# A change to a kernel

A Trainium2 kernel in raw Bass. Each change is traced through the code before it is run; then its result is given, and at the end why.

## The inputs

From the reference program:

~~~python
kernel_name = 'mk_gps_d1_gnn_r32_1caf4e'
~~~

The reference program's inputs, by name, type and shape:

~~~text
x: float32 [3125, 256]
src: int32 [50000]
dst: int32 [50000]
edge_attr_128: float32 [50000, 128]
L0_gnn_W_edge: float32 [128, 256]
L0_gnn_b_edge: float32 [256]
L0_gnn_W1: float32 [256, 256]
L0_gnn_b1: float32 [256]
L0_gnn_W2: float32 [256, 256]
L0_gnn_b2: float32 [256]
L0_gnn_eps: float32 []
L0_gnn_gamma: float32 [256]
L0_gnn_beta: float32 [256]
L0_mix_Wq: float32 [256, 256]
L0_mix_Wkv: float32 [512, 256]
L0_mix_Wproj: float32 [256, 256]
L0_mix_bproj: float32 [256]
L0_ffn_Wr: float32 [256, 8]
L0_ffn_br: float32 [8]
L0_ffn_ln_g: float32 [8, 256]
L0_ffn_ln_b: float32 [8, 256]
L0_ffn_W1: float32 [8, 256, 1024]
L0_ffn_b1: float32 [8, 1024]
L0_ffn_W2: float32 [8, 1024, 256]
L0_ffn_b2: float32 [8, 256]
~~~

## The kernel

This version passes the check below. Parts that the changes do not touch are left out, as marked.

~~~python
import concourse.bass as bass
from concourse import mybir
from contextlib import ExitStack
F32 = mybir.dt.float32
F32R = mybir.dt.float32r
I32 = mybir.dt.int32
ALU = mybir.AluOpType
ACT = mybir.ActivationFunctionType
AX = mybir.AxisListType
PE = mybir.EngineType.PE
DVE = mybir.EngineType.DVE
ACT_ENGINE = mybir.EngineType.Activation
POOL = mybir.EngineType.Pool
P = 128
NODES, DIM = 3125, 256
EDGES, EDGE_DIM = 50000, 128
EXPERTS, HIDDEN = 8, 1024
HEAD_DIM = 32
HALVES = DIM // P
TILE = 125
TILES = NODES // TILE
CHUNK_TILES = 5
CHUNKS = TILES // CHUNK_TILES
GT = 6
GROUP = GT * P
GROUPS = -(-EDGES // GROUP)
# ... lines 27 to 32 left out
WINDOW = P
# ... lines 34 to 36 left out
NODES_PAD = COLS * COL_CHUNKS
# ... lines 38 to 44 left out
W_PIECE = 512
RAWS = 3
# ... lines 47 to 53 stand in the diff
DMA_ROWS = 112
assert GROUPS % 2 == 0 and SLOTS <= LIST and YS == TOKS and MAIN % TOKS == 0 and MAIN % 2 == 0 and CHUNKS % 2 == 1 and 2 * (TILES + COL_CHUNKS) + 2 == GROUPS == SPLITS + 2
class Chain:
    def __init__(self, eng, sem, base=0):
        self.eng, self.sem, self.base, self.n = eng, sem, base, 0
# ... lines 59 to 62 left out
def build(nc, a, out):
    with ExitStack() as ctx:
        def sb(name, shape, dt=F32):
            return ctx.enter_context(nc.sbuf_tensor(name, shape, dt))
        def sem(name):
            return ctx.enter_context(nc.semaphore(name))
        node_table = nc.dram_tensor("node_table", [NODES, DIM], F32).ap()
# ... lines 70 to 75 left out
        qT = sb("qT", [P, HALVES, NODES_PAD])
        xs = sb("xs", [P, TILES, DIM])
        work_offset = next_offset()
        work = sb("work", [P, 9216])
        wts_offset = next_offset()
        wts = sb("wts", [P, 10752])
        def view(t, lo, *dims):
            n = 1
            for d in dims:
                n *= d
            v = t[:, lo:lo + n]
            if len(dims) == 2:
                v = v.rearrange("p (a b) -> p a b", b=dims[1])
            if len(dims) == 3:
                v = v.rearrange("p (a b c) -> p a b c", b=dims[1], c=dims[2])
            return v
        ea = view(work, 0, 2, GT, EDGE_DIM)
        xg_work = view(work, 1536, 2, GT, DIM)
# ... lines 94 to 101 stand in the diff
        xnT = view(work, 5120, 4 * CHUNK_TILES, TILE).rearrange("p (u t h) c -> p u t h c", u=2, h=HALVES)
        ob = view(work, 6400, 2, 2 * CHUNK_TILES, P)
        oa = view(work, 0, 2, 2 * CHUNK_TILES, P)
        rt = view(work, 0, 6, TILES, EXPERTS)
        oh = work[:, 5120:5120 + 4 * CHUNK_TILES * LIST].rearrange("p (u s t c) -> p u s t c", u=2, s=2, t=CHUNK_TILES)
        tok = view(work, 0, TOKS, DIM)
# ... lines 108 to 121 left out
        agg = view(wts, 5120, DIM)
        early = wts[:, 5376:]
        dst_i = early[0:GROUPS, 0:GROUP].bitcast(I32)
        dst_f = early[0:GROUPS, 768:768 + GROUP]
# ... lines 126 to 131 stand in the diff
        srcT = sb("srcT", [P, GROUPS, GT], I32)
        idx_cur = sb("idx_cur", [P, GT], I32)
        base_row = sb("base_row", [1, P], I32)
        miss_i = sb("miss_i", [1, 1], I32)
        gstat = sb("gstat", [GROUPS, 4])
        w_edge = sb("w_edge", [P, DIM])
        eaT = sb("eaT", [P, 2, GT, P])
        w1 = sb("w1", [P, HALVES, DIM])
        w2 = sb("w2", [P, HALVES, DIM])
        wqT = sb("wqT", [P, HALVES, DIM])
# ... lines 142 to 147 stand in the diff
        B1, B2, GAMMA, BETA, BPROJ = range(5)
        eps1 = sb("eps1", [P, 1])
        tiny = sb("tiny", [P, 1])
        ln_g = sb("ln_g", [P, EXPERTS, HALVES])
        ln_b = sb("ln_b", [P, EXPERTS, HALVES])
        iota_i = sb("iota_i", [P, P], I32)
        iota_f = sb("iota_f", [P, P])
        part_i = sb("part_i", [P, 1], I32)
        part_f = sb("part_f", [P, 1])
        ident = sb("ident", [P, P])
        below = sb("below", [P, P])
        ones = sb("ones", [P, P])
# ... lines 160 to 166 stand in the diff
        eq = sb("eq", [P, HALVES, TILE])
        rq = sb("rq", [P, HALVES, TILE])
# ... lines 169 to 181 left out
        tokid = sb("tokid", [P, TILES])
        tokid_i = sb("tokid_i", [P, TILES], I32)
# ... lines 184 to 188 left out
        first_i = sb("first_i", [1, EXPERTS], I32)
        more_i = sb("more_i", [1, 1], I32)
        tokc = sb("tokc", [P, TOKS], I32)
        rowc = sb("rowc", [P, 2], I32)
        banks = ctx.enter_context(nc.psum_tensor("banks", [P, 8 * 512], F32))
# ... lines 194 to 202 stand in the diff
        pool_passed = sem("pool_passed")
        consts_made = sem("consts_made")
# ... lines 205 to 207 left out
        var_ready = sem("var_ready")
        sd_ready = sem("sd_ready")
# ... lines 210 to 216 stand in the diff
        ids_T = sem("ids_T")
        ids_used = sem("ids_used")
        tables_ready = sem("tables_ready")
        wT_ready = sem("wT_ready")
        wT_copied = sem("wT_copied")
# ... lines 222 to 226 left out
        eaT_ps = sem("eaT_ps")
# ... lines 228 to 231 left out
        onehot_ready = sem("onehot_ready")
        agg_ready = sem("agg_ready")
# ... lines 234 to 240 stand in the diff
        mx_k = sem("mx_k")
        mx_q = sem("mx_q")
        mx_q_out = sem("mx_q_out")
# ... lines 244 to 327 left out
        def node_rows(dram, sbuf, c):
            d = dram[bass.ds(c * CHUNK_TILES * TILE, CHUNK_TILES * TILE), :].rearrange("(t p) d -> p t d", p=TILE)
            return [(d[0:DMA_ROWS], sbuf[0:DMA_ROWS]), (d[DMA_ROWS:TILE], sbuf[DMA_ROWS:TILE])]
# ... lines 331 to 344 left out
        def transpose_edges(pe, n, r, u, fresh=False):
            pe.wait_ge(ea_in[u], 16 * (r + 1))
            if not fresh:
                pe.wait_ge(eaT_ready, n)
            for j in range(GT):
                last = nc.tensor.transpose(bank[j // 3][:, (j % 3) * P:(j % 3 + 1) * P], ea[:, u, j], ident[:])
            return last
# ... lines 352 to 381 left out
        def copy_edges(act, n, u, fresh, alone=0):
# ... lines 383 to 385 left out
            nc.scalar.copy(eaT[:, u].rearrange("p (b k) c -> p b (k c)", b=2), eaT_out).then_inc(eaT_ready, 1)
# ... lines 387 to 395 left out
        def add_nodes(dve, n, r, b, u):
            for q in range(PAIRS):
                dve.wait_ge(e_ready, PAIRS * n + q + 1)
                dve.wait_ge(xg_in[b][q], 32 * (r + 1))
                nc.vector.tensor_tensor(msg[:, u, 2 * q:2 * q + 2],
                                        bank[2 + q][:].rearrange("p (k c) -> p k c", k=2),
                                        xg[b][:, 2 * q:2 * q + 2], ALU.add).then_inc(sums_done, 1)
        def add_window(dve, n, start, mixed, fresh=False):
# ... lines 404 to 406 left out
            dve.wait_ge(mx_h, mixed)
            w = hT[:, :, bass.ds(start, WINDOW)]
            nc.vector.tensor_tensor(w, bank[5][:, DIM:2 * DIM].rearrange("p (h c) -> p h c", h=HALVES),
                                    w, ALU.add).then_inc(agg_read, 1)
        def mixed_by(n):
            return min(TILES, n // 2 + 1)
# ... lines 413 to 428 left out
        def store_split(sp, i):
            e, lo = i // W_PIECES, i % W_PIECES * W_PIECE
            sp.wait_ge(raw_low, i + 1)
            sp.dma_start(split_table[e, :, lo:lo + W_PIECE], raw_hi[i % RAWS][:].bitcast(F32)).then_inc(split_stored[i % RAWS], 16)
            sp.dma_start(split_table[e, :, W_COLS + lo:W_COLS + lo + W_PIECE], raw_lo[i % RAWS][:].bitcast(F32)).then_inc(split_stored[i % RAWS], 16)
        def round_high(act, i):
# ... lines 435 to 437 left out
            nc.scalar.copy(raw_hi[i % RAWS][:], raw[i % RAWS]).then_inc(raw_high, 1)
# ... lines 439 to 446 left out
        def load_biases(sp, e):
            sp.dma_start(bias[:, e % 2, 0:HIDDEN], a["L0_ffn_b1"][e].partition_broadcast(P)).then_inc(bias_in[e % 2], 16)
            sp.dma_start(bias[:, e % 2, HIDDEN:HIDDEN + DIM], a["L0_ffn_b2"][e].partition_broadcast(P)).then_inc(bias_in[e % 2], 16)
        @block.sync
        def _(sp):
            def load_x(c):
                for d, s in node_rows(a["x"], xs[:, c * CHUNK_TILES:(c + 1) * CHUNK_TILES], c):
                    sp.dma_start(s, d).then_inc(x_in[c], 16)
            load_x(0)
            sp.wait_ge(ids_memset, 2)
            for name, t in (("dst", dst_i), ("src", src_i)):
                v = a[name]
                full = (GROUPS - 1) * GROUP
                sp.dma_start(t[0:GROUPS - 1], v[0:full].rearrange("(g e) -> g e", e=GROUP)).then_inc(ids_in, 16)
                sp.dma_start(t[GROUPS - 1:GROUPS, 0:TAIL], v[full:EDGES].unsqueeze(0)).then_inc(ids_in, 16)
            for c in range(1, CHUNKS):
# ... lines 463 to 490 stand in the diff
                    load_raw(sp, n - 3)
                c = n - 2 * TILES - 1
                if 0 <= c < CHUNKS:
                    for d, s in node_rows(a["x"], xs[:, c * CHUNK_TILES:(c + 1) * CHUNK_TILES], c):
                        sp.dma_start(s, d).then_inc(x_again, 16)
            load_tail(sp, GROUPS - 1, 1, 0)
            for i in range(GROUPS - 4, SPLITS):
# ... lines 498 to 504 stand in the diff
                    n0 = (w + 1) * GROUPS
                    with sp.Fori(0, GROUPS - 1) as g:
# ... lines 507 to 525 left out
            sp.wait_ge(y_sum, CHUNKS)
# ... lines 527 to 530 left out
            for e in range(EXPERTS):
                if e == 1:
                    sp.wait_ge(x1_stats, CHUNKS)
                    sp.wait_ge(tk_ready, CHUNKS)
                    sp.wait_ge(x1_stored, 32 * CHUNKS)
# ... lines 536 to 553 left out
        def _(pool):
            step = Chain(pool, pool_chain)
            nc.gpsimd.iota(iota_i[:], pattern=[[1, P]], base=0, channel_multiplier=0).then_inc(consts_made, 1)
            nc.gpsimd.iota(part_i[:], pattern=[[1, 1]], base=0, channel_multiplier=1).then_inc(consts_made, 1)
            nc.gpsimd.iota(tokid_i[:], pattern=[[TILE, TILES]], base=0, channel_multiplier=1).then_inc(consts_made, 1)
            step(nc.gpsimd.memset(ident[:], 0.0))
            nc.gpsimd.affine_select(out=ident[:], in_=ident[:], compare_op=ALU.not_equal, fill=1.0, base=0,
                                    pattern=[[-1, P]], channel_multiplier=1).then_inc(consts_made, 1)
            nc.gpsimd.memset(ones[:], 1.0).then_inc(consts_made, 1)
            step(nc.gpsimd.memset(below[:], 1.0))
            nc.gpsimd.affine_select(out=below[:], in_=below[:], compare_op=ALU.is_gt, fill=0.0, base=0,
                                    pattern=[[1, P]], channel_multiplier=-1).then_inc(consts_made, 1)
            step(nc.gpsimd.memset(blocks[:], 0.0))
# ... lines 567 to 587 stand in the diff
                if n >= NB:
                    pool.wait_ge(sums_done, PAIRS * (n - NB + 1))
                for j in range(GT):
# ... lines 591 to 596 stand in the diff
                    with pool.Fori(0, GROUPS) as g:
                        m = w * GROUPS + g
# ... lines 599 to 611 left out
            def add_attention(c, u):
                pool.wait_ge(y_relu, 2 * c + 2)
                nc.gpsimd.tensor_tensor(y_cur[:, u], y_cur[:, u], qT[:, :, bass.ds(c * (CHUNK_TILES * TILE), CHUNK_TILES * TILE)],
                                        ALU.add).then_inc(y_sum, 1)
            for c in range(CHUNKS):
                add_attention(c, c % 2)
            def weigh_slots(c, u, fresh):
                if not fresh:
                    pool.wait_ge(list_step, c - 1)
                ts_ = bass.ds(c * CHUNK_TILES, CHUNK_TILES)
# ... lines 622 to 630 left out
            for u in range(2):
                pool.wait_ge(tk_stored[u], 32 * ((CHUNKS + 1 - u) // 2))
            pool.wait_ge(x1_stored, 32 * CHUNKS)
# ... lines 634 to 644 left out
            def put(j, u, b, fresh=False):
# ... lines 646 to 651 left out
                pool.indirect_dma_start(out=out, out_offset=bass.IndirectOffsetOnAxis(ap=rowc[:, u:u + 1], axis=0),
                                        in_=ys[:, b], in_offset=None, bounds_check=NODES - 1, oob_is_err=False,
                                        compute_op=ALU.add).then_inc(acc_in, 16)
# ... lines 655 to 671 left out
                    put(MAIN + k, k % 2, k)
            with pool.Else():
# ... lines 674 to 726 stand in the diff
                for h in range(HALVES):
                    last = nc.tensor.matmul(bank[7][:, h * (P + 2):h * (P + 2) + P + 1], k_t[0:TILE, h * P:(h + 1) * P],
# ... lines 729 to 731 left out
            def context_transpose():
                pe.wait_ge(ctx_masked, 4)
                pe.wait_ge(mx_q_out, 2 * TILES)
# ... lines 735 to 754 left out
            def attn_out(c):
# ... lines 756 to 759 left out
                for o in range(HALVES):
                    for h in range(HALVES):
# ... lines 762 to 768 stand in the diff
                if n + 1 < GROUPS:
                    transpose_group(n + 1)
# ... lines 771 to 791 left out
            with pe.If(again > 0):
# ... lines 793 to 797 left out
                with pe.Fori(0, WINDOWS) as w:
                    with pe.Fori(0, GROUPS) as g:
                        n = (w + 1) * GROUPS + g
                        transpose_edges(pe, n, n - GROUPS + GROUPS // 2, 0).then_inc(eaT_ps, 1)
# ... lines 802 to 968 left out
        def _(act):
            loads = [
                (w_natural[:, 0:2], a["L0_mix_Wq"].rearrange("(r p) c -> p r c", p=P)),
                (w_natural[:, 2:6], a["L0_mix_Wkv"].rearrange("(r p) c -> p r c", p=P)),
                (w_natural[:, 6:8], a["L0_mix_Wproj"].rearrange("(r p) c -> p r c", p=P)),
# ... lines 974 to 1003 stand in the diff
                    act.wait_ge(mx_k, t)
                    act.wait_ge(mx_ctx, t)
                nc.scalar.activation(ek[0:TILE], bank[6][0:TILE, 0:DIM], ACT.Exp).then_inc(mx_kv_out, 1)
                nc.scalar.activation(rk[0:TILE], bank[6][0:TILE, 0:DIM], ACT.Relu).then_inc(mx_kv_out, 1)
                nc.scalar.copy(v_t[0:TILE, :, 0:P], bank[6][0:TILE, DIM:2 * DIM].rearrange("p (h c) -> p h c", h=HALVES)
                               ).then_inc(mx_kv_out, 1)
            def mix_q(t):
                act.wait_ge(mx_q, t + 1)
                if t >= 1:
                    act.wait_ge(mx_qT, t)
                nc.scalar.activation(eq[:], by_half(bank[6]), ACT.Exp).then_inc(mx_q_out, 1)
                nc.scalar.activation(rq[:], by_half(bank[6]), ACT.Relu).then_inc(mx_q_out, 1)
# ... lines 1016 to 1019 left out
            def copy_attn_w():
                act.wait_ge(aw_ps, 1)
                nc.scalar.copy(attn_w[:], bank[7][:].rearrange("p (h c) -> p h c", h=2)).then_inc(aw_ready, 1)
# ... lines 1023 to 1029 left out
            def attn_bias(c):
                for o in range(HALVES):
                    act.wait_ge(ao_ps, 2 * c + o + 1)
                    nc.scalar.activation(qT[:, o, c * COLS:(c + 1) * COLS], bank[6 + o][:, 0:COLS], ACT.Identity,
# ... lines 1034 to 1041 stand in the diff
                    copy_group(n + 1)
                if 1 <= n <= 2 * TILES:
                    if n % 2 == 1:
                        mix_kv(n // 2)
# ... lines 1046 to 1051 stand in the diff
                if n > DEN0 and (n - DEN0 - 1) % 2 == 0 and (n - DEN0 - 1) // 2 < COL_CHUNKS:
                    attn_den((n - DEN0 - 1) // 2)
# ... lines 1054 to 1096 left out
            nc.scalar.activation(bns[:, 1], bns[:, 0], ACT.Sqrt).then_inc(bn_sd, 1)
# ... lines 1098 to 1104 left out
            def normalise(c, r, u, fresh):
                ts_ = bass.ds(c * CHUNK_TILES, CHUNK_TILES)
                act.wait_ge(l2_var, c + 1)
                nc.scalar.activation(ln[0:TILE, 6:8, ts_], ln[0:TILE, 2:4, ts_], ACT.Sqrt).then_inc(l2_sd, 1)
# ... lines 1109 to 1138 left out
            act.wait_ge(tk_ready, CHUNKS)
# ... lines 1140 to 1152 left out
            def slot_high(j, u, fresh):
# ... lines 1154 to 1156 left out
                nc.scalar.copy(xeT_hi[:, u], xeT[:, u]).then_inc(xe_hi, 1)
# ... lines 1158 to 1189 left out
        def _(dve):
            step = Chain(dve, dve_chain)
            def moments_to_ln(chain, t, n):
                s = st[0:TILE, bass.ds(t, n)].rearrange("p t s -> p s t")
                L = ln[0:TILE, :, bass.ds(t, n)]
                chain(nc.vector.tensor_tensor(L[:, 0], s[:, 1], s[:, 4], ALU.subtract))
                chain(nc.vector.tensor_tensor(L[:, 1], s[:, 1], s[:, 4], ALU.add))
                chain(nc.vector.tensor_tensor(L[:, 0], L[:, 0], L[:, 0], ALU.mult))
                chain(nc.vector.tensor_tensor(L[:, 2], s[:, 2], s[:, 5], ALU.add))
                chain(nc.vector.scalar_tensor_tensor(out=L[:, 2], in0=L[:, 2], scalar=4.0 / DIM, in1=L[:, 0],
                                                     op0=ALU.mult, op1=ALU.add))
# ... lines 1201 to 1264 stand in the diff
                if t >= 1:
                    dve.wait_ge(mx_ctx, t)
                nc.vector.scalar_tensor_tensor(out=k_t[0:TILE], in0=ek[0:TILE], scalar=1.0, in1=rk[0:TILE],
                                               op0=ALU.min, op1=ALU.add).then_inc(mx_k, 1)
            def mix_q(t):
                dve.wait_ge(mx_q_out, 2 * t + 2)
                nc.vector.scalar_tensor_tensor(out=qT[:, :, t * TILE:(t + 1) * TILE], in0=eq[:], scalar=1.0, in1=rq[:],
                                               op0=ALU.min, op1=ALU.add).then_inc(mx_qT, 1)
            def mask_context():
                dve.wait_ge(mx_ctx, TILES)
                for h in range(HALVES):
                    c = bank[7][:, h * (P + 2):h * (P + 2) + P + 1]
                    nc.vector.tensor_tensor(ctx_m[:, h], c[:, 0:P], blocks[:], ALU.mult).then_inc(ctx_masked, 1)
                    nc.vector.tensor_scalar(ksum_m[:, h], blocks[:], c[:, P:P + 1], None, ALU.mult
                                            ).then_inc(ctx_masked, 1)
            def attn_inverse(c, k):
# ... lines 1281 to 1283 left out
                nc.vector.reciprocal(d, d).then_inc(den_inv, 1)
            def attn_norm(c):
# ... lines 1286 to 1288 left out
                nc.vector.scalar_tensor_tensor(out=qn, in0=dinv[:, c % 2], scalar=1e6,
                                               in1=qT[:, :, c * COLS:(c + 1) * COLS],
                                               op0=ALU.min, op1=ALU.mult).then_inc(qn_ready, 1)
# ... lines 1292 to 1327 left out
            with dve.If(again > 0):
                nc.vector.tensor_scalar(rel, rel, float(WINDOW), None, ALU.is_ge).then_inc(pass_tables, 1)
                dve.wait_ge(pass_tables, 1)
                nc.vector.scalar_tensor_tensor(out=rel, in0=dst_f, scalar=float(4 * FAR), in1=rel,
                                               op0=ALU.add, op1=ALU.mult).then_inc(pass_tables, 1)
                dve.wait_ge(pass_tables, 2)
                nc.vector.tensor_scalar(rel, rel, float(4 * FAR), None, ALU.subtract).then_inc(pass_tables, 1)
# ... lines 1335 to 1338 left out
                with dve.Fori(0, WINDOWS) as w:
# ... lines 1340 to 1346 left out
                    nc.vector.tensor_scalar(relT[:], relT[:], float(WINDOW), None, ALU.subtract).then_inc(pass_done, 1)
# ... lines 1348 to 1363 left out
            nc.vector.tensor_scalar(bns[:, 0], mv[:, :, 1], LN_EPS, None, ALU.add).then_inc(bn_var, 1)
            dve.wait_ge(bn_sd, 1)
            step(nc.vector.reciprocal(bns[:, 1], bns[:, 1]))
            step(nc.vector.tensor_tensor(bns[:, 2], bns[:, 1], cvec[:, GAMMA], ALU.mult))
# ... lines 1368 to 1373 stand in the diff
                    rows = xs[0:TILE, bass.ds(c * CHUNK_TILES + 2 * b, m)]
                    nc.vector.tensor_tensor(rows, bank[b][0:TILE, 0:m * DIM].rearrange("p (m d) -> p m d", m=m), rows,
                                            ALU.add).then_inc(x1_ready, 1)
# ... lines 1377 to 1383 left out
            def norm_of_rows(c):
                chain = Chain(dve, l2_chain, c * L2_STEPS)
                ts_ = bass.ds(c * CHUNK_TILES, CHUNK_TILES)
# ... lines 1387 to 1391 left out
                nc.vector.tensor_scalar(L[3], L[3], LN_EPS, None, ALU.add).then_inc(l2_var, 1)
# ... lines 1393 to 1395 left out
                nc.vector.scalar_tensor_tensor(out=L[5], in0=L[1], scalar=-0.5, in1=L[4],
                                               op0=ALU.mult, op1=ALU.mult).then_inc(l2_ready, 1)
                assert chain.n == L2_STEPS
            def scale_logits(c):
                dve.wait_ge(tk_lg, c + 1)
                back = ln[0:TILE, 7, bass.ds(c * CHUNK_TILES, CHUNK_TILES)].unsqueeze(2).to_broadcast([TILE, CHUNK_TILES, EXPERTS])
                nc.vector.tensor_tensor(logits[0:TILE, bass.ds(c * CHUNK_TILES, CHUNK_TILES)],
                                        bank[(7, 3)[c % 2]][0:TILE, 0:CHUNK_TILES * EXPERTS].rearrange("p (t e) -> p t e", e=EXPERTS),
                                        back, ALU.mult).then_inc(tk_scaled, 1)
# ... lines 1405 to 1416 left out
            dve.wait_ge(tk_scaled, CHUNKS)
# ... lines 1418 to 1431 left out
            nc.vector.tensor_tensor(R[:, 2], R[:, 0], R[:, 1], ALU.add).then_inc(cnt_ready, 1)
# ... lines 1433 to 1444 left out
            X = ex[0:TILE]
# ... lines 1446 to 1463 left out
            def mark_slots(c, u, fresh):
# ... lines 1465 to 1467 left out
                ts_ = bass.ds(c * CHUNK_TILES, CHUNK_TILES)
# ... lines 1469 to 1574 left out
~~~

## The check

Each version is built for the chip and then run in the instruction-level simulator with its race detector on. The run must end, and the outputs must be finite and agree with the reference within bounds. A version can fail by a data race, a semaphore race, a deadlock, NaN or inf, wrong values, a read of memory that it has not written, or a refusal by the build. The simulator fills memory that was never written with NaN and refuses most reads of bytes that still belong to an earlier tile. The race detector takes semaphore waits and drains, with what follows from them, as order. Queue order serves between TensorE's matmuls and transposes, except in the row-tile case below; on another engine it does not order a compute instruction's write after an earlier compute instruction's read, whatever the distance. It also counts as data races, when nothing orders them, two engines on one PSUM bank and 32-partition quadrant, reads included; two matmuls from different row tiles of one tiling mode into one bank and quadrant; and two Pool instructions in which different Q7 cores both read or both write the same 16 partitions, the cores being counted from each operand's start partition. A wait on an engine's compute instruction covers its earlier compute instructions. Most reads of SBUF or PSUM bytes last written under another tensor's name are refused, padding included.

## Change 1, to the kernel above

~~~diff
--- before.py
+++ after.py
@@ -47,7 +47,11 @@
 STORE_LAG = 6
 W_PIECES = W_COLS // W_PIECE
 SPLITS = EXPERTS * W_PIECES
-CONST_DMAS = 18
+CONST_DMAS = 10
+WEIGHT_DMAS = 8
+XW = 264
+STAGES = 4
+LEAD = ((0,), (1, 2), (3, 4))
 L2_STEPS = 10
 FAR = 8192
 LN_EPS = 1e-5
@@ -94,8 +98,8 @@
         xg = [xg_work[:, 0], xg_work[:, 1]]
         msg = view(work, 4608, 2, GT, DIM)
         onehot = view(work, 7680, 2, GT, P)
-        table_stage = view(work, 1536, 2, CHUNK_TILES, DIM)
-        w_natural = view(work, 6144, 8, DIM)
+        table_stage = view(work, 1536, STAGES * CHUNK_TILES, DIM).rearrange("p (u t) d -> p u t d", u=STAGES)
+        w_natural = view(work, 7168, 8, DIM)
         z1 = view(work, 0, 2, HALVES, COLS)
         y_cur = view(work, 0, 2, HALVES, CHUNK_TILES * TILE)
         xn_cur = view(work, 2560, 2, CHUNK_TILES, DIM)
@@ -126,6 +130,7 @@
         rel = early[0:GROUPS, 1536:1536 + GROUP]
         src_i = early[0:GROUPS, 2304:2304 + GROUP].bitcast(I32)
         src_f = early[0:GROUPS, 3072:3072 + GROUP]
+        span = early[0:GROUPS, 3840:3840 + GROUP]
         qn = view(early, 2304, HALVES, COLS)
         dinv = view(early, 3200, 2, HALVES, COLS)
         relT = sb("relT", [P, GROUPS, GT])
@@ -142,6 +147,7 @@
         wkvT = sb("wkvT", [P, HALVES, 2 * DIM])
         wpT = sb("wpT", [P, HALVES, DIM])
         wr = sb("wr", [P, HALVES, EXPERTS])
+        wc = sb("wc", [P, HALVES, EXPERTS])
         br = sb("br", [P, EXPERTS])
         b_edge = sb("b_edge", [P, DIM])
         cvec = sb("cvec", [P, 5, HALVES])
@@ -160,7 +166,6 @@
         blocks = sb("blocks", [P, P])
         st = sb("st", [P, TILES, 6])
         ln = sb("ln", [P, 8, TILES])
-        xT_t = sb("xT_t", [P, 2, HALVES, P])
         ek = sb("ek", [P, DIM])
         k_t = sb("k_t", [P, DIM])
         v_t = sb("v_t", [P, HALVES, P + 2])
@@ -194,9 +199,16 @@
         bank = [banks[:, i * 512:(i + 1) * 512] for i in range(8)]
         pair01 = banks[:, 0:2 * 512].rearrange("p (b c) -> p b c", b=2)
         eaT_out = pair01[:, :, 0:3 * P]
-        xT_out = pair01[:, :, 3 * P:3 * P + TILE]
         x_in = [sem(f"x_in{c}") for c in range(CHUNKS)]
         consts_in = sem("consts_in")
+        weights_in = sem("weights_in")
+        xT_ps = sem("xT_ps")
+        xT_copied = sem("xT_copied")
+        wc_ready = sem("wc_ready")
+        xw_done = sem("xw_done")
+        top_ready = sem("top_ready")
+        top_T = sem("top_T")
+        miss_known = sem("miss_known")
         b_edge_in = sem("b_edge_in")
         ids_in = sem("ids_in")
         pool_chain = sem("pool_chain")
@@ -210,7 +222,7 @@
         ln_ready = sem("ln_ready")
         xn_ready = sem("xn_ready")
         rows_ready = sem("rows_ready")
-        rows_stored = [sem(f"rows_stored{i}") for i in range(2)]
+        rows_stored = [sem(f"rows_stored{i}") for i in range(STAGES)]
         ids_memset = sem("ids_memset")
         rel_ready = sem("rel_ready")
         base_T = sem("base_T")
@@ -234,7 +246,6 @@
         agg_read = sem("agg_read")
         agg_copied = sem("agg_copied")
         agg_T = sem("agg_T")
-        mx_xT = sem("mx_xT")
         mx_h = sem("mx_h")
         mx_kv = sem("mx_kv")
         mx_kv_out = sem("mx_kv_out")
@@ -463,28 +474,24 @@
                 load_x(c)
             load_edges(sp, 0, 0, 0, True)
             load_edges(sp, 1, 1, 1, True)
-            loads = [
-                (eps1[:], a["L0_gnn_eps"].partition_broadcast(P)),
-                (wr[:], a["L0_ffn_Wr"].rearrange("(k p) e -> p k e", p=P)),
-                (br[:], a["L0_ffn_br"].partition_broadcast(P)),
-            ]
+            loads = [(br[:], a["L0_ffn_br"].partition_broadcast(P))]
             for n, name in enumerate(("L0_gnn_b1", "L0_gnn_b2", "L0_gnn_gamma", "L0_gnn_beta", "L0_mix_bproj")):
                 loads.append((cvec[:, n], a[name].rearrange("(h p) -> p h", p=P)))
             for t, name in ((ln_g, "L0_ffn_ln_g"), (ln_b, "L0_ffn_ln_b")):
                 for h in range(HALVES):
                     loads.append((t[:, :, h], a[name][:, h * P:(h + 1) * P].rearrange("e p -> p e")))
-            assert len(loads) + 6 == CONST_DMAS
-            with nc.allow_non_contiguous_dma(reason="small columns of constants"):
-                for s, d in loads:
-                    sp.dma_start(s, d).then_inc(consts_in, 16)
+            assert len(loads) == CONST_DMAS
             for c in range(CHUNKS):
                 sp.wait_ge(rows_ready, c + 1)
-                for d, s in node_rows(node_table, table_stage[:, c % 2], c):
-                    sp.dma_start(d, s).then_inc(rows_stored[c % 2], 16)
+                for d, s in node_rows(node_table, table_stage[:, c % STAGES], c):
+                    sp.dma_start(d, s).then_inc(rows_stored[c % STAGES], 16)
             for i in range(RAWS):
                 load_raw(sp, i)
             for n in range(2, GROUPS - 1):
                 load_edges(sp, n, n, n % 2, False)
+                with nc.allow_non_contiguous_dma(reason="small columns of constants"):
+                    for s, d in loads[2 * (n - 2):2 * (n - 1)]:
+                        sp.dma_start(s, d).then_inc(consts_in, 16)
                 if n >= STORE_LAG:
                     store_split(sp, n - STORE_LAG)
                 if n >= RAWS + 3:
@@ -498,7 +505,7 @@
                 load_raw(sp, i)
             for i in range(GROUPS - 1 - STORE_LAG, SPLITS):
                 store_split(sp, i)
-            sp.wait_ge(tables_ready, 3)
+            sp.wait_ge(miss_known, 1)
             again = sp.value_load(miss_i[0:1, 0:1], min_val=0, max_val=1)
             with sp.If(again > 0):
                 with sp.Fori(0, WINDOWS) as w:
@@ -567,21 +574,12 @@
             for b in range(P // HEAD_DIM):
                 s = slice(b * HEAD_DIM, (b + 1) * HEAD_DIM)
                 step(nc.gpsimd.memset(blocks[s, s], 1.0))
-            nc.gpsimd.memset(xT_t[:], 0.0).then_inc(consts_made, 1)
             nc.gpsimd.memset(tiny[:], 1e-30).then_inc(tiny_made, 1)
             nc.gpsimd.memset(qT[:, :, NODES:NODES_PAD], 0.0).then_inc(consts_made, 1)
             nc.gpsimd.memset(v_t[:], 1.0).then_inc(consts_made, 1)
             nc.gpsimd.memset(hT[:], 0.0).then_inc(h_zero, 1)
-            pool.wait_ge(b_edge_in, 16)
-            for c in range(CHUNKS - 1):
-                pool.wait_ge(xn_ready, CHUNK_TILES * (c + 1))
-                if c >= 2:
-                    pool.wait_ge(rows_stored[c % 2], 32 * (c // 2))
-                nc.gpsimd.tensor_tensor(table_stage[0:TILE, c % 2], xs[0:TILE, c * CHUNK_TILES:(c + 1) * CHUNK_TILES],
-                                        b_edge[0:TILE].unsqueeze(1).to_broadcast([TILE, CHUNK_TILES, DIM]), ALU.add
-                                        ).then_inc(rows_ready, 1)
-            for c in range(2):
-                pool.wait_ge(rows_stored[c], 32 * ((CHUNKS + 1 - c) // 2))
+            for u in range(STAGES):
+                pool.wait_ge(rows_stored[u], 32 * len(range(u, CHUNKS, STAGES)))
             pool.wait_ge(tables_ready, 3)
             for n in range(GROUPS):
                 rows = P if n < GROUPS - 1 else TAIL_ROWS
@@ -591,6 +589,7 @@
                     pool.indirect_dma_start(out=xg[n % NB][0:rows, j], out_offset=None, in_=node_table,
                                             in_offset=bass.IndirectOffsetOnAxis(ap=srcT[0:rows, n, j:j + 1], axis=0)
                                             ).then_inc(xg_in[n % NB][j // 2], 16)
+            pool.wait_ge(miss_known, 1)
             again = pool.value_load(miss_i[0:1, 0:1], min_val=0, max_val=1)
             with pool.If(again > 0):
                 with pool.Fori(0, WINDOWS) as w:
@@ -674,53 +673,71 @@
                 pool.nop()
         @block.tensor
         def _(pe):
-            pe.wait_ge(consts_made, 9)
+            pe.wait_ge(consts_made, 8)
+            def x_transpose(c):
+                pe.wait_ge(xn_ready, CHUNK_TILES * (c + 1))
+                pe.wait_ge(xT_copied, 3 * c)
+                for k in range(CHUNK_TILES):
+                    for h in range(HALVES):
+                        o = ((k % 2) * HALVES + h) * TILE
+                        last = nc.tensor.transpose(bank[k // 2][:, o:o + TILE],
+                                                   xs[0:TILE, c * CHUNK_TILES + k, h * P:(h + 1) * P], ident[0:TILE, 0:TILE])
+                last.then_inc(xT_ps, 1)
+            def x_route(c):
+                pe.wait_ge(wc_ready, 1)
+                pe.wait_ge(xT_copied, 3 * c + 3)
+                for t in range(c * CHUNK_TILES, (c + 1) * CHUNK_TILES):
+                    for h in range(HALVES):
+                        last = nc.tensor.matmul(bank[7][0:TILE, XW + t * EXPERTS:XW + (t + 1) * EXPERTS],
+                                                qT[:, h, t * TILE:(t + 1) * TILE], wc[:, h], start=(h == 0), stop=(h == 1))
+                last.then_inc(xw_done, 1)
             pe.wait_ge(rel_ready, 1)
-            nc.tensor.transpose(bank[6][0:1, 0:GROUPS], gstat[:, 0:1], ident[0:GROUPS, 0:GROUPS])
-            nc.tensor.transpose(bank[6][0:1, P:P + GROUPS], gstat[:, 1:2], ident[0:GROUPS, 0:GROUPS]).then_inc(base_T, 1)
+            nc.tensor.transpose(bank[6][0:1, 0:GROUPS], gstat[:, 0:1], ident[0:GROUPS, 0:GROUPS]).then_inc(base_T, 1)
             for j in range(GT):
                 nc.tensor.transpose(bank[4][:, j * GROUPS:(j + 1) * GROUPS], rel[:, j:GROUP:GT], ident[0:GROUPS, 0:GROUPS])
             for j in range(GT):
                 last = nc.tensor.transpose(bank[5][:, j * GROUPS:(j + 1) * GROUPS], src_f[:, j:GROUP:GT], ident[0:GROUPS, 0:GROUPS])
             last.then_inc(ids_T, 1)
-            pe.wait_ge(consts_in, CONST_DMAS * 16)
+            x_transpose(0)
+            pe.wait_ge(weights_in, WEIGHT_DMAS * 16)
+            pe.wait_ge(tables_ready, 3)
+            for k in range(HALVES):
+                nc.tensor.matmul(bank[7][:, 0:EXPERTS], ones[:], wr[:, k], start=(k == 0), stop=(k == 1))
             for rb in range(8):
                 for k in range(HALVES):
                     if rb < 2:
-                        o = bank[0][:, k * 256 + rb * P:k * 256 + (rb + 1) * P]
+                        o = bank[3][:, k * 256 + rb * P:k * 256 + (rb + 1) * P]
                     elif rb < 6:
-                        o = bank[1 + k][:, (rb - 2) * P:(rb - 1) * P]
+                        o = bank[4 + k][:, (rb - 2) * P:(rb - 1) * P]
                     else:
-                        o = bank[3][:, k * 256 + (rb - 6) * P:k * 256 + (rb - 5) * P]
+                        o = bank[6][:, k * 256 + (rb - 6) * P:k * 256 + (rb - 5) * P]
                     last = nc.tensor.transpose(o, w_natural[:, rb, k * P:(k + 1) * P], ident[:])
             last.then_inc(wT_ready, 1)
+            x_transpose(1)
+            x_transpose(2)
+            x_route(0)
+            x_transpose(3)
+            x_route(1)
+            x_transpose(4)
+            x_route(2)
             pe.wait_ge(wT_copied, 4)
-            pe.wait_ge(tables_ready, 3)
-            def mix_transpose(t):
-                pe.wait_ge(xn_ready, t + 1)
+            pe.wait_ge(top_ready, 1)
+            nc.tensor.transpose(bank[6][0:1, 0:GROUPS], gstat[:, 1:2], ident[0:GROUPS, 0:GROUPS]).then_inc(top_T, 1)
+            def transpose_group(n):
+                transpose_edges(pe, n, n // 2, n % 2, n == 0).then_inc(eaT_ps, 1)
+            def mix_kv(t):
+                pe.wait_ge(mx_q_out, 2 * t)
+                if t == 0:
+                    pe.wait_ge(miss_known, 1)
                 for k in range(HALVES):
-                    last = nc.tensor.transpose(bank[k][:, 3 * P:3 * P + TILE], xs[0:TILE, t, k * P:(k + 1) * P],
-                                               ident[0:TILE, 0:TILE])
-                return last
-            def transpose_group(n):
-                if n > 0:
-                    pe.wait_ge(mx_h, mixed_by(n - 1))
-                last = transpose_edges(pe, n, n // 2, n % 2, n == 0)
-                if n % 2 == 0 and n < 2 * TILES:
-                    last = mix_transpose(n // 2)
-                last.then_inc(eaT_ps, 1)
-            def mix_kv(t):
-                pe.wait_ge(mx_xT, t + 1)
-                pe.wait_ge(mx_q_out, 2 * t)
-                for k in range(HALVES):
-                    last = nc.tensor.matmul(bank[6][0:TILE, :], xT_t[:, t % 2, k, 0:TILE], wkvT[:, k], start=(k == 0), stop=(k == 1))
+                    last = nc.tensor.matmul(bank[6][0:TILE, :], qT[:, k, t * TILE:(t + 1) * TILE], wkvT[:, k], start=(k == 0), stop=(k == 1))
                 last.then_inc(mx_kv, 1)
             def mix_q(t):
                 pe.wait_ge(mx_kv_out, 3 * t + 3)
                 for o in range(HALVES):
                     for k in range(HALVES):
-                        last = nc.tensor.matmul(bank[6][:, o * P:(o + 1) * P], wqT[:, k, o * P:(o + 1) * P],
-                                                xT_t[:, t % 2, k], start=(k == 0), stop=(k == 1))
+                        last = nc.tensor.matmul(bank[6][:, o * P:o * P + TILE], wqT[:, k, o * P:(o + 1) * P],
+                                                qT[:, k, t * TILE:(t + 1) * TILE], start=(k == 0), stop=(k == 1))
                 last.then_inc(mx_q, 1)
             def mix_context(t):
                 pe.wait_ge(mx_k, t + 1)
@@ -762,7 +779,10 @@
                         last = nc.tensor.matmul(bank[6 + o][:, 0:COLS], attn_w[:, h, o * P:(o + 1) * P], qn[:, h],
                                                 start=(h == 0), stop=(h == 1))
                     last.then_inc(ao_ps, 1)
+            pe.wait_ge(xT_copied, 3 * CHUNKS)
             transpose_group(0)
+            x_route(3)
+            x_route(4)
             for n in range(GROUPS):
                 if n >= 2:
                     turn_window(pe, n - 2)
@@ -974,30 +994,44 @@
                 (w_edge[:], a["L0_gnn_W_edge"]),
                 (w1[:], a["L0_gnn_W1"].rearrange("(k p) c -> p k c", p=P)),
                 (w2[:], a["L0_gnn_W2"].rearrange("(k p) c -> p k c", p=P)),
+                (eps1[:], a["L0_gnn_eps"].partition_broadcast(P)),
+                (wr[:], a["L0_ffn_Wr"].rearrange("(k p) e -> p k e", p=P)),
             ]
+            assert len(loads) == WEIGHT_DMAS
             act.dma_start(b_edge[:], a["L0_gnn_b_edge"].partition_broadcast(P)).then_inc(b_edge_in, 16)
-            for s, d in loads:
-                act.dma_start(s, d).then_inc(consts_in, 16)
+            with nc.allow_non_contiguous_dma(reason="small columns of constants"):
+                for s, d in loads:
+                    act.dma_start(s, d).then_inc(weights_in, 16)
             act.wait_ge(tiny_made, 1)
-            for c in range(CHUNKS):
-                ts_ = slice(c * CHUNK_TILES, (c + 1) * CHUNK_TILES)
-                act.wait_ge(var_ready, c + 1)
-                nc.scalar.activation(ln[0:TILE, 3, ts_], ln[0:TILE, 2, ts_], ACT.Sqrt).then_inc(sd_ready, 1)
-                act.wait_ge(ln_ready, c + 1)
-                for t in range(c * CHUNK_TILES, (c + 1) * CHUNK_TILES):
+            def normalise_x(r, chunks):
+                lo, hi = chunks[0] * CHUNK_TILES, (chunks[-1] + 1) * CHUNK_TILES
+                act.wait_ge(var_ready, r + 1)
+                nc.scalar.activation(ln[0:TILE, 3, lo:hi], ln[0:TILE, 2, lo:hi], ACT.Sqrt).then_inc(sd_ready, 1)
+                act.wait_ge(ln_ready, r + 1)
+                for t in range(lo, hi):
                     nc.scalar.activation(xs[0:TILE, t], xs[0:TILE, t], ACT.Identity, bias=ln[0:TILE, 5, t:t + 1],
                                          scale=ln[0:TILE, 4, t:t + 1]).then_inc(xn_ready, 1)
+            def copy_xT(c):
+                act.wait_ge(xT_ps, c + 1)
+                for b, m in enumerate((2, 2, 1)):
+                    t = c * CHUNK_TILES + 2 * b
+                    nc.scalar.copy(qT[:, :, t * TILE:(t + m) * TILE].rearrange("p h (m c) -> p h m c", m=m),
+                                   bank[b][:, 0:m * HALVES * TILE].rearrange("p (m h c) -> p h m c", m=m, h=HALVES)
+                                   ).then_inc(xT_copied, 1)
+            normalise_x(0, LEAD[0])
+            copy_xT(0)
+            normalise_x(1, LEAD[1])
+            copy_xT(1)
             act.wait_ge(wT_ready, 1)
-            nc.scalar.copy(wqT[:], bank[0][:].rearrange("p (k c) -> p k c", k=2)).then_inc(wT_copied, 1)
+            nc.scalar.copy(wqT[:], bank[3][:].rearrange("p (k c) -> p k c", k=2)).then_inc(wT_copied, 1)
             for k in range(2):
-                nc.scalar.copy(wkvT[:, k], bank[1 + k][:]).then_inc(wT_copied, 1)
-            nc.scalar.copy(wpT[:], bank[3][:].rearrange("p (k c) -> p k c", k=2)).then_inc(wT_copied, 1)
+                nc.scalar.copy(wkvT[:, k], bank[4 + k][:]).then_inc(wT_copied, 1)
+            nc.scalar.copy(wpT[:], bank[6][:].rearrange("p (k c) -> p k c", k=2)).then_inc(wT_copied, 1)
+            normalise_x(2, LEAD[2])
+            for c in range(2, CHUNKS):
+                copy_xT(c)
             act.wait_ge(xn_ready, TILES)
             nc.scalar.preload_act_table(ACT.Exp)
-            def mix_xT(t):
-                if t >= 2:
-                    act.wait_ge(mx_q, t - 1)
-                nc.scalar.copy(xT_t[:, t % 2, :, 0:TILE], xT_out).then_inc(mx_xT, 1)
             def mix_kv(t):
                 act.wait_ge(mx_kv, t + 1)
                 if t >= 1:
@@ -1034,8 +1068,6 @@
                                          bias=cvec[:, BPROJ, o:o + 1]).then_inc(ao_ready, 1)
             def copy_group(n):
                 copy_edges(act, n, n % 2, n < 2)
-                if n % 2 == 0 and n < 2 * TILES:
-                    mix_xT(n // 2)
             copy_group(0)
             for n in range(GROUPS):
                 if n + 1 < GROUPS:
@@ -1046,6 +1078,7 @@
                     else:
                         mix_q(n // 2 - 1)
                 if n == 2 * TILES:
+                    act.wait_ge(consts_in, CONST_DMAS * 16)
                     copy_context()
                 if n == DEN0:
                     copy_attn_w()
@@ -1201,64 +1234,72 @@
                 chain(nc.vector.tensor_scalar(L[:, 2], L[:, 2], 0.25, LN_EPS, ALU.mult, ALU.add))
             nc.vector.memset(dst_i, FAR).then_inc(ids_memset, 1)
             nc.vector.memset(src_i, 0).then_inc(ids_memset, 1)
-            def norm_of_x(c):
-                dve.wait_ge(x_in[c], 32)
-                ts_ = slice(c * CHUNK_TILES, (c + 1) * CHUNK_TILES)
-                for t in range(c * CHUNK_TILES, (c + 1) * CHUNK_TILES):
-                    last = nc.vector.bn_stats(st[0:TILE, t], xs[0:TILE, t])
+            def norm_of_x(r, chunks):
+                lo, n = chunks[0] * CHUNK_TILES, len(chunks) * CHUNK_TILES
+                for c in chunks:
+                    dve.wait_ge(x_in[c], 32)
+                    for t in range(c * CHUNK_TILES, (c + 1) * CHUNK_TILES):
+                        last = nc.vector.bn_stats(st[0:TILE, t], xs[0:TILE, t])
                 step(last)
-                moments_to_ln(step, c * CHUNK_TILES, CHUNK_TILES)
+                moments_to_ln(step, lo, n)
                 dve.sem_inc(var_ready, 1)
-                dve.wait_ge(sd_ready, c + 1)
-                step(nc.vector.reciprocal(ln[0:TILE, 4, ts_], ln[0:TILE, 3, ts_]))
-                nc.vector.scalar_tensor_tensor(out=ln[0:TILE, 5, ts_], in0=ln[0:TILE, 1, ts_], scalar=-0.5,
-                                               in1=ln[0:TILE, 4, ts_], op0=ALU.mult, op1=ALU.mult).then_inc(ln_ready, 1)
-            norm_of_x(0)
+                dve.wait_ge(sd_ready, r + 1)
+                step(nc.vector.reciprocal(ln[0:TILE, 4, lo:lo + n], ln[0:TILE, 3, lo:lo + n]))
+                nc.vector.scalar_tensor_tensor(out=ln[0:TILE, 5, lo:lo + n], in0=ln[0:TILE, 1, lo:lo + n], scalar=-0.5,
+                                               in1=ln[0:TILE, 4, lo:lo + n], op0=ALU.mult, op1=ALU.mult).then_inc(ln_ready, 1)
+            def add_bias(c):
+                dve.wait_ge(xn_ready, CHUNK_TILES * (c + 1))
+                if c >= STAGES:
+                    dve.wait_ge(rows_stored[c % STAGES], 32)
+                nc.vector.tensor_tensor(table_stage[0:TILE, c % STAGES], xs[0:TILE, c * CHUNK_TILES:(c + 1) * CHUNK_TILES],
+                                        b_edge[0:TILE].unsqueeze(1).to_broadcast([TILE, CHUNK_TILES, DIM]), ALU.add
+                                        ).then_inc(rows_ready, 1)
+            norm_of_x(0, LEAD[0])
             dve.wait_ge(ids_in, 64)
             step(nc.vector.tensor_copy(dst_f, dst_i))
             step(nc.vector.tensor_reduce(gstat[:, 0:1], dst_f, AX.X, ALU.min))
             step(nc.vector.tensor_scalar(gstat[:, 0:1], gstat[:, 0:1], 0.0, float(NODES - 1), ALU.max, ALU.min))
             step(nc.vector.tensor_scalar(rel, dst_f, gstat[:, 0:1], None, ALU.subtract))
-            step(nc.vector.scalar_tensor_tensor(out=src_f, in0=dst_f, scalar=float(FAR), in1=rel,
-                                                op0=ALU.is_lt, op1=ALU.mult))
-            step(nc.vector.tensor_reduce(gstat[:, 1:2], src_f, AX.X, ALU.max))
             step(nc.vector.tensor_copy(src_f, src_i))
             nc.vector.memset(gstat[:, 2:3], 0.0).then_inc(rel_ready, 1)
-            norm_of_x(1)
-            dve.wait_ge(consts_made, 9)
+            norm_of_x(1, LEAD[1])
+            dve.wait_ge(b_edge_in, 16)
+            add_bias(0)
+            dve.wait_ge(consts_made, 8)
             step(nc.vector.tensor_copy(iota_f[:], iota_i[:]))
-            step(nc.vector.tensor_copy(part_f[:], part_i[:]))
-            step(nc.vector.tensor_copy(tokid[:], tokid_i[:]))
             dve.wait_ge(ids_T, 1)
             nc.vector.tensor_copy(srcT[:], bank[5][:, 0:GT * GROUPS].rearrange("p (j g) -> p g j", j=GT)
                                   ).then_inc(tables_ready, 1)
-            step(nc.vector.tensor_copy(relT[:], bank[4][:, 0:GT * GROUPS].rearrange("p (j g) -> p g j", j=GT)))
-            step(nc.vector.tensor_copy(base_row[:, 0:GROUPS], bank[6][0:1, 0:GROUPS]))
-            step(nc.vector.tensor_reduce(gstat[0:1, 3:4], bank[6][0:1, P:P + GROUPS], AX.X, ALU.max))
-            nc.vector.tensor_scalar(miss_i[:], gstat[0:1, 3:4], float(WINDOW), None, ALU.is_ge).then_inc(tables_ready, 1)
-            nc.vector.memset(gstat[:, 2:3], 0.0).then_inc(tables_ready, 1)
-            dve.wait_ge(tables_ready, 3)
-            for c in range(2, CHUNKS):
-                norm_of_x(c)
-            dve.wait_ge(b_edge_in, 16)
-            dve.wait_ge(xn_ready, TILES)
-            dve.wait_ge(rows_stored[0], 64)
-            dve.wait_ge(rows_ready, CHUNKS - 1)
-            nc.vector.tensor_tensor(table_stage[0:TILE, 0], xs[0:TILE, TILES - CHUNK_TILES:TILES],
-                                    b_edge[0:TILE].unsqueeze(1).to_broadcast([TILE, CHUNK_TILES, DIM]), ALU.add
-                                    ).then_inc(rows_ready, 1)
-            dve.wait_ge(consts_in, CONST_DMAS * 16)
+            nc.vector.tensor_copy(relT[:], bank[4][:, 0:GT * GROUPS].rearrange("p (j g) -> p g j", j=GT)
+                                  ).then_inc(tables_ready, 1)
+            nc.vector.tensor_copy(base_row[:, 0:GROUPS], bank[6][0:1, 0:GROUPS]).then_inc(tables_ready, 1)
+            norm_of_x(2, LEAD[2])
+            for c in range(1, CHUNKS - 1):
+                add_bias(c)
+            dve.wait_ge(wT_ready, 1)
+            nc.vector.scalar_tensor_tensor(out=wc[:], in0=bank[7][:, 0:EXPERTS].unsqueeze(1).to_broadcast([P, HALVES, EXPERTS]),
+                                           scalar=-1.0 / DIM, in1=wr[:], op0=ALU.mult, op1=ALU.add).then_inc(wc_ready, 1)
+            add_bias(CHUNKS - 1)
             step(nc.vector.tensor_scalar(eps1[:], eps1[:], 1.0, None, ALU.add))
-            dve.wait_ge(wT_ready, 1)
+            step(nc.vector.tensor_copy(part_f[:], part_i[:]))
+            step(nc.vector.tensor_copy(tokid[:], tokid_i[:]))
+            step(nc.vector.scalar_tensor_tensor(out=span, in0=dst_f, scalar=float(FAR), in1=rel,
+                                                op0=ALU.is_lt, op1=ALU.mult))
+            nc.vector.tensor_reduce(gstat[:, 1:2], span, AX.X, ALU.max).then_inc(top_ready, 1)
+            dve.wait_ge(top_T, 1)
+            step(nc.vector.tensor_reduce(gstat[0:1, 3:4], bank[6][0:1, 0:GROUPS], AX.X, ALU.max))
+            nc.vector.tensor_scalar(miss_i[:], gstat[0:1, 3:4], float(WINDOW), None, ALU.is_ge).then_inc(miss_known, 1)
+            dve.wait_ge(miss_known, 1)
             def mix_h(t):
                 if t >= 2:
                     dve.wait_ge(agg_read, 2 * t - 3)
                 w = hT[:, :, t * TILE:(t + 1) * TILE]
-                nc.vector.scalar_tensor_tensor(out=w, in0=xT_out, scalar=eps1[:], in1=w, op0=ALU.mult, op1=ALU.add
-                                               ).then_inc(mx_h, 1)
+                nc.vector.scalar_tensor_tensor(out=w, in0=qT[:, :, t * TILE:(t + 1) * TILE], scalar=eps1[:], in1=w,
+                                               op0=ALU.mult, op1=ALU.add).then_inc(mx_h, 1)
             def h_group(n):
                 if n % 2 == 0 and n < 2 * TILES:
-                    dve.wait_ge(mx_xT, n // 2 + 1)
+                    if n // 2 % CHUNK_TILES == 0:
+                        dve.wait_ge(xT_copied, 3 * (n // 2 // CHUNK_TILES + 1))
                     mix_h(n // 2)
             def mix_k(t):
                 dve.wait_ge(mx_kv_out, 3 * t + 3)
@@ -1368,6 +1409,7 @@
             step(nc.vector.tensor_tensor(bns[:, 0], bns[:, 2], mv[:, :, 0], ALU.mult))
             nc.vector.tensor_tensor(bns[:, 3], cvec[:, BETA], bns[:, 0], ALU.subtract).then_inc(bn_ready, 1)
             dve.wait_ge(x_again, 32 * CHUNKS)
+            dve.wait_ge(consts_in, CONST_DMAS * 16)
             def residual(c):
                 dve.wait_ge(y_T, c + 1)
                 for b, m in enumerate((2, 2, 1)):
~~~

### Trace

1. Hunks in order.
   - Constants: CONST_DMAS 10, WEIGHT_DMAS 8, XW 264, STAGES 4, LEAD.
   - `work` views: `table_stage` has four stages, `w_natural` moves to 7168.
   - `span` goes at early 3840; `wc` is added, `xT_t` and `xT_out` removed.
   - Semaphores: eight new ones, `rows_stored` has 4, `mx_xT` is gone.
   - SP: ten constant loads are spread over n=2..6, stores use `c % STAGES`, and the branch waits `miss_known`.
   - Pool: loses the bias adds and the `xT_t` memset.
   - PE: `x_transpose`, `x_route`, weight transposes in banks 3-6, column sums in bank 7, mixing from `qT`.
   - ACT: eight weight DMAs, three `normalise_x` rounds, `copy_xT`, a late `consts_in` wait.
   - DVE: grouped statistics, all bias adds, `wc`, late miss computation, `mix_h` from `qT`.

2. Do the `work` views collide? `table_stage` is 4*5*256 = 5120 elements, 1536..6656. `ea` is 0..1536. `w_natural` is 8*256 = 2048, 7168..9216, exactly the end of `work`. The first DMAs and bias adds are disjoint. `xg_work` (1536..4608) overlaps stages 0-2, but Pool first waits `rows_stored[u]` for 64, 32, 32, 32, which matches two 16-count DMAs per chunk and chunk 4 reusing stage 0. `msg` (4608..7680) overlaps stages 2 and 3, and `add_nodes` waits `xg_in`, whose gathers follow those waits. `msg` and `onehot` overlap `w_natural`; DVE passes `wT_ready` first, after every PE read of it.

3. `span` is 3840..4608 of early, ending at wts 9984. Does it hit live data? `rel`, `dst_f` and `src_f` end at 3840. `dinv` starts at 3200, with COLS near 448, but is used much later. The last read of `span` increments `top_ready`; PE waits it, increments `top_T`, and DVE waits that, so later writes are ordered. Raw-buffer views in the left-out lines are unseen. SBUF falls by 2048 bytes for `xT_t` and grows by 64 for `wc`.

4. Counts. The `consts_made` increments are iotas 3, ident, ones, below, qT, v_t = 8, as both waits say. ACT loads are 3+3+2 = 8, so 128. SP loads are 1+5+4 = 10; slices [0:2] at n=2 through [8:10] at n=6 issue all ten, and n=7 gives an empty slice.

5. Is there a cycle in the start-up? DVE `norm_of_x(0)` raises `var_ready` to 1, ACT gives `sd_ready` 1, DVE `ln_ready` 1, ACT `xn_ready` 5. DVE then does the ids and `rel_ready`. PE issues id transposes and `x_transpose(0)` (copied >= 0), ACT copies to 3. DVE `norm_of_x(1)` meets ACT's round 1, giving `xn_ready` 15. DVE runs `add_bias(0)` and reaches `tables_ready` 3. PE, holding weights 128, reaches `wT_ready`, then `x_transpose(1)`; ACT copies to 6, passes `wT_ready`, copies weights and meets DVE's round 2, with `xn_ready` 25.

6. Does `x_route(0)` stall PE before something DVE needs for `wc_ready`? DVE needs round 2, `add_bias(1..3)` with `xn_ready` 20 at most, and `wT_ready`. None needs a PE step after `x_transpose(2)`. PE `x_transpose(3)` needs copied 9 and `x_transpose(4)` needs 12; ACT supplies them from `xT_ps` 3 and 4. `add_bias(4)` waits `rows_stored[0]` 32; SP stored chunk 0 after `rows_ready` 1. PE then waits `top_ready`, produced without PE. No cycle appears. The wait for 32 cannot be met by chunk 4, whose store waits `rows_ready` 5.

7. Banks. `x_transpose` columns reach 3*125+125 = 500, within a bank, in order (m h c), which is what `copy_xT` reads. Chunk c+1 waits `xT_copied` 3(c+1). Weight transposes into 4, 5 and 6 wait `tables_ready` 3, DVE's last read of them. The top transpose into bank 6 waits `wT_copied` 4. `mix_kv(0)` waits `miss_known`, after DVE's read of it. Banks 0-2 pass to edges after `xT_copied` 15.

8. Bank 7: DVE reads columns 0:8 after `wT_ready`, and PE next writes bank 7 in `x_route`, after `wc_ready`. Routing columns run 264..464; context columns end at 259. Could a `start` in `x_route` clear context bits, which the Trainium skill's PSUM page says it does over the whole bank and quadrant? `x_route(3)` and `x_route(4)` come before the group loop, so every context matmul is later. Each route pair is start then accumulate with nothing between. No printed line reads the routing result or waits `xw_done`; that is unused work.

9. Do the removed waits leave reads uncovered? DVE no longer waits `tables_ready` for `relT` and `base_row`, but `wT_ready` follows PE's wait for 3, which covers them. `wr` and `eps1` are covered by PE's weights wait through `wT_ready`. `miss_i`: SP, Pool, PE and DVE wait `miss_known`; ACT's waits on `mx_kv` carry PE's wait. `cvec` GAMMA is read by DVE before its new `consts_in` wait, yet `bn_sd` comes from ACT after ACT's wait at n=50.

10. In-place `qT`: DVE `mix_h(t)` reads tile t and DVE `mix_q(t)` overwrites it, and DVE queue order does not serve. The group sums follow `mix_h(t)` on DVE; PE waits for them in its window work, and `mix_q` returns by `mx_q` and `mx_q_out`. The exact loop placement is left out; it likely puts window 2t and its DVE inputs before PE's `mix_q(t)`. PE's reads for kv and q precede `mx_q`. PE `x_route(4)` precedes both. For t=0, 12 and 24, tiles 0..125, 1500..1625 and 3000..3125 lie below the padding at 3125, which Pool zeroes.

11. The dropped `mx_h` wait on PE protected the x columns in banks 0 and 1. Nothing reads them now, and `transpose_edges` still waits `eaT_ready`. Dropping DVE's `rows_ready` wait also removes an order after Pool's `hT` memset. Is `mix_h(0)` otherwise ordered? `h_zero` exists for that memset, but its waiter is in left-out lines. This remains the open place.

12. Legality: `wc` takes one PSUM input and one SBUF input, both [P,2,8]. `copy_xT` has three free dims. `mix_q` writes 125 columns per half, and `eq` takes 125. The column-sum matmul uses `ones` and gives the same sum in all partitions. Values are unchanged: `qT` holds the same transposed normalised x.

13. Forecast: a pass. The riskiest new access is DVE's overwrite of `qT` after `mix_h` read it, closed by `dve.wait_ge(mx_q_out, 2 * t + 2)` behind PE's waits on later DVE work. The remaining doubt is a race on `hT` if `h_zero` is waited too late.

Verdict before the run: it passes the check (chance of passing: 80 in 100).

### Result

The version passed the check.

## Why change 1 passed

A near version failed with a data race:

~~~text
PsumBankConflict: PSUM bank conflict (core 0): PE WRITE(banks) and the earlier Activation READ(banks) both use PSUM bank 0, partitions 0-31, and nothing orders them: the earlier instruction is Activation instruction #54 and engine PE is only synchronized with Activation instructions through #53.
Prior Instruction I-8528 : ACT TensorCopy wait:S[xT_ps]>=5 out=[dt.float32@qT_set+2500:[[6272, 128], [3136, 2], [1, 250]]] in=[dt.float32@banks_set:[[4096, 128], [125, 2], [250, 2], [1, 125]]]  update:S[xT_copied]++1
[cut]
~~~

From that version to this one:

~~~diff
--- before.py
+++ after.py
@@ -780,4 +780,5 @@
                                                 start=(h == 0), stop=(h == 1))
                     last.then_inc(ao_ps, 1)
+            pe.wait_ge(xT_copied, 3 * CHUNKS)
             transpose_group(0)
             x_route(3)
@@ -1409,4 +1410,5 @@
             nc.vector.tensor_tensor(bns[:, 3], cvec[:, BETA], bns[:, 0], ALU.subtract).then_inc(bn_ready, 1)
             dve.wait_ge(x_again, 32 * CHUNKS)
+            dve.wait_ge(consts_in, CONST_DMAS * 16)
             def residual(c):
                 dve.wait_ge(y_T, c + 1)
~~~

The easiest place to break is the hand-over of banks 0 and 1 from the transposed x rows to the first edge group. `x_transpose(4)` fills banks 0-2, and ACT's `copy_xT(4)` reads them in three copies, raising `xT_copied` from 12 to 15. `transpose_group(0)` then writes banks 0 and 1 with `fresh` true, so `transpose_edges` skips its `eaT_ready` wait. Only `pe.wait_ge(xT_copied, 3 * CHUNKS)`, for 15, orders these writes after the copies.

The near version lacks that line. PE's highest `xT_copied` wait before group 0 is then 12, from `x_transpose(4)`; `x_route(2)` waits only 9. The message fits: the prior ACT copy waits `xT_ps` >= 5 and writes `qT` from 2500, which is tile 20, the first copy of chunk 4. PE is synchronized through #53, and this copy is #54. The PE write is likely the first edge transpose of group 0, since the message does not print it.

The deciding rule comes from the check's text and the message: two engines on one PSUM bank and quadrant need an order. The PSUM page supports it for the chip. The other added line, DVE's `consts_in` wait, does not bear on this message.

The trace in hindsight. The forecast was right. Step 7 decided it: "Banks 0-2 pass to edges after `xT_copied` 15" is the order that the near version lacks. Step 13 instead ranked the `qT` overwrite as riskiest.

Step 11 is false at one point: "`transpose_edges` still waits `eaT_ready`". For group 0, `n == 0` is passed as `fresh`, so that wait is skipped, and the new `xT_copied` wait for 15 protects it.

Step 10's order rested partly on left-out loop lines, and step 11's `hT` doubt on the unseen waiter of `h_zero`. The pass settles both for the checker only.

To carry over. When a change moves a producer's PSUM output into banks that another stage takes over, check that the first, `fresh` write there waits for the other engine's last copy, and count that semaphore to the final chunk.
